# A change to a kernel

A Trainium2 kernel in Tile for eight cores. Each change is traced through the code before it is run; then its result is given, and at the end why.

## The inputs

From the reference program:

~~~python
kernel_name = 'mk_adaln_ffn_d2_seqx_r4_6b55d6'
~~~

The reference program's inputs, by name, type and shape, before any split over the cores:

~~~text
x: bfloat16 [16, 256, 512]
cond_2048: bfloat16 [16, 512]
L0_cond_rms_weight: bfloat16 [512]
L0_cond_Wk: bfloat16 [512, 512]
L0_cond_Wo: bfloat16 [512, 512]
L0_cond_ln_gamma: bfloat16 [512]
L0_cond_ln_beta: bfloat16 [512]
L0_ffn_w1: bfloat16 [2048, 512]
L0_ffn_w2: bfloat16 [2048, 512]
L0_ffn_w3: bfloat16 [512, 2048]
L1_ffn_Wr: bfloat16 [512, 8]
L1_ffn_We: bfloat16 [8, 512, 512]
L1_ffn_be: bfloat16 [8, 512]
~~~

## The kernel

This version passes the check below.

~~~python
from concourse import mybir
from concourse.masks import make_identity
F32 = mybir.dt.float32
BF16 = mybir.dt.bfloat16
F16 = mybir.dt.float16
U32 = mybir.dt.uint32
ALU = mybir.AluOpType
AF = mybir.ActivationFunctionType
AX = mybir.AxisListType
PE, DVE, ACT, POOL = mybir.EngineType.PE, mybir.EngineType.DVE, mybir.EngineType.Activation, mybir.EngineType.Pool
EIGHT = ("core_a", "core_b", "hbm")
GROUPS = [list(range(8))]
MAGIC = 1536.0
def input_shard_spec():
    return {
        "x": (EIGHT, None, None),
        "L0_ffn_w1": (EIGHT, None),
        "L0_ffn_w2": (EIGHT, None),
        "L0_ffn_w3": (None, EIGHT),
    }
class Sched:
    def __init__(self, free, rings):
        self.free = dict(free)
        self.rings = rings
        self.tasks = {}
    def add(self, name, eng, dur, fn, deps=(), prio=None, take=None, give=(), after=0.0):
        self.tasks[name] = dict(name=name, eng=eng, dur=dur, fn=fn, deps=list(deps), prio=prio, take=take,
                                give=[give] if isinstance(give, str) else list(give), after=after)
    def run(self, lat=0.12):
        ts = self.tasks
        users = {n: [] for n in ts}
        for t in ts.values():
            for d in t["deps"]:
                users[d].append(t["name"])
        def prio(n):
            t = ts[n]
            if t["prio"] is None:
                t["prio"] = min([prio(u) for u in users[n]], default=1e9) - 0.01
            return t["prio"]
        for n in ts:
            prio(n)
        givers = {}
        for t in ts.values():
            for k in t["give"]:
                givers.setdefault(k, []).append(t["name"])
        done, held = {}, {r: [] for r in self.rings}
        left = list(ts)
        while left:
            cand = {}
            for n in left:
                t = ts[n]
                if any(d not in done for d in t["deps"]):
                    continue
                est = max(self.free[t["eng"]], t["after"])
                for d in t["deps"]:
                    est = max(est, done[d] + (lat if ts[d]["eng"] != t["eng"] else (0.06 if t["eng"] != PE else 0.0)))
                if t["take"]:
                    ring, key = t["take"]
                    h = held[ring]
                    if len(h) >= self.rings[ring]:
                        old = givers[h[-self.rings[ring]]]
                        if any(g not in done for g in old):
                            continue
                        est = max(est, max(done[g] for g in old) + lat)
                cand.setdefault(t["eng"], []).append((est, t["prio"], n))
            assert cand, left
            best = None
            for e, c in cand.items():
                first = min(c)[0]
                pick = min((x for x in c if x[0] <= first + 0.15), key=lambda x: (x[1], x[0]))
                if best is None or pick[0] < best[0]:
                    best = pick
            est, _, n = best
            t = ts[n]
            t["fn"]()
            done[n] = est + t["dur"]
            self.free[t["eng"]] = done[n]
            if t["take"]:
                held[t["take"][0]].append(t["take"][1])
            left.remove(n)
        return done
def kernel(tc, ins, outs):
    nc = tc.nc
    x_d, cond_d = ins["x"], ins["cond_2048"]
    out_d = outs[0]
    V, S, G, T = nc.vector, nc.scalar, nc.gpsimd, nc.tensor
    with (
        tc.sbuf_pool(name="const", bufs=1) as cp,
        tc.sbuf_pool(name="work", bufs=2) as wp,
        tc.sbuf_pool(name="dual", bufs=2) as dp,
        tc.sbuf_pool(name="small", bufs=4) as sp,
        tc.psum_pool(name="pmm", bufs=4) as pmm,
        tc.psum_pool(name="ptr", bufs=2) as ptr,
        tc.psum_pool(name="pacc", bufs=2) as pacc,
    ):
        region = tc.manual_schedule(engines={PE, DVE, ACT, POOL})
        region.__enter__()
        st_cm = tc.sbuf_pool(name="start", bufs=1)
        stp = st_cm.__enter__()
        x_sb = cp.tile([128, 4, 512], BF16, name="x_sb")
        w12n = [stp.tile([128, 2, 512], BF16, name=f"w{k}n") for k in (1, 2)]
        w3n = stp.tile([128, 4, 256], BF16, name="w3n")
        wkn = stp.tile([128, 4, 512], BF16, name="wkn")
        won = stp.tile([128, 4, 512], BF16, name="won")
        condn = stp.tile([16, 512], BF16, name="condn")
        rmsn = stp.tile([4, 128], BF16, name="rmsn")
        gam = cp.tile([128, 512], BF16, name="gam")
        bet = cp.tile([128, 512], BF16, name="bet")
        wr = cp.tile([128, 4, 8], BF16, name="wr")
        be = cp.tile([8, 512], BF16, name="be")
        nc.sync.dma_start(out=x_sb[:], in_=x_d[:, :, :].rearrange("b (p t) c -> p b (t c)", t=2))
        nc.scalar.dma_start(out=condn[:], in_=cond_d[:, :])
        nc.scalar.dma_start(out=w12n[0][:], in_=ins["L0_ffn_w1"][:, :].rearrange("(j p) c -> p j c", p=128))
        nc.sync.dma_start(out=wkn[:], in_=ins["L0_cond_Wk"][:, :].rearrange("(a p) c -> p a c", p=128))
        nc.scalar.dma_start(out=w12n[1][:], in_=ins["L0_ffn_w2"][:, :].rearrange("(j p) c -> p j c", p=128))
        nc.sync.dma_start(out=rmsn[:], in_=ins["L0_cond_rms_weight"][:].rearrange("(a p) -> a p", p=128))
        nc.sync.dma_start(out=w3n[:], in_=ins["L0_ffn_w3"][:, :].rearrange("(a p) c -> p a c", p=128))
        nc.sync.dma_start(out=won[:], in_=ins["L0_cond_Wo"][:, :].rearrange("(a p) c -> p a c", p=128))
        nc.sync.dma_start(out=gam[:], in_=ins["L0_cond_ln_gamma"][:].partition_broadcast(128))
        nc.sync.dma_start(out=bet[:], in_=ins["L0_cond_ln_beta"][:].partition_broadcast(128))
        nc.sync.dma_start(out=wr[:], in_=ins["L1_ffn_Wr"][:, :].rearrange("(a p) e -> p a e", p=128))
        nc.sync.dma_start(out=be[:], in_=ins["L1_ffn_be"][:, :])
        sq = cp.tile([128, 512], BF16, name="sq")
        zb = stp.tile([128, 512], BF16, name="zb")
        V.memset(zb[:], 0.0)
        idb = cp.tile([128, 128], BF16, name="idb")
        make_identity(nc, idb[:])
        idh = cp.tile([128, 128], F16, name="idh")
        V.tensor_copy(idh[:], idb[:])
        id16 = cp.tile([16, 16], F32, name="id16")
        V.tensor_copy(id16[:], idb[0:16, 0:16])
        onesf = cp.tile([128, 128], F32, name="onesf")
        V.memset(onesf[:], 1.0)
        indf = cp.tile([128, 8], F32, name="indf")
        V.tensor_reduce(out=indf[:], in_=idb[:].rearrange("p (n k) -> p n k", k=16), axis=AX.X, op=ALU.add)
        ind = cp.tile([128, 8], BF16, name="ind")
        V.tensor_copy(ind[:], indf[:])
        mask2 = cp.tile([128, 64], BF16, name="mask2")
        V.tensor_tensor(out=mask2[:], in0=idb[:, 0:64], in1=idb[:, 64:128], op=ALU.add)
        iota8 = cp.tile([128, 8], F32, name="iota8")
        G.iota(iota8[:], pattern=[[1, 8]], base=0, channel_multiplier=0, allow_small_or_imprecise_dtypes=True)
        mhalf = cp.tile([128, 1], F32, name="mhalf")
        V.memset(mhalf[:], -0.5)
        coef = cp.tile([128, 8, 18], BF16, name="coef")
        V.memset(coef[:], 0.0)
        X = [cp.tile([128, 8, 136], BF16, name=f"X{b}") for b in range(2)]
        for b in range(2):
            V.memset(X[b][:, :, 0:8], 0.0)
        part = cp.tile([128, 3], F32, name="part")
        allpart = cp.tile([128, 8, 3], F32, name="allpart")
        w12 = [cp.tile([128, 8, 512], BF16, name=f"w12_{q}") for q in range(4)]
        w3 = [cp.tile([128, 8, 512], BF16, name=f"w3_{j}") for j in range(2)]
        sjs = [dp.tile([128, 2, 2, 4, 64], BF16, name="two") for j in range(2)]
        s12 = [sjs[q // 2][:, q % 2] for q in range(4)]
        s3 = [cp.tile([128, 512], BF16, name=f"s3_{j}") for j in range(2)]
        mw = cp.tile([128, 3], F32, name="mw")
        sw = cp.tile([128, 3], F32, name="sw")
        wq = [stp.tile([128, 2, 512], F16, name=f"wq{k}") for k in range(2)]
        w3q = stp.tile([128, 4, 256], F16, name="w3q")
        wkT = stp.tile([128, 4, 512], BF16, name="wkT")
        woT = stp.tile([128, 4, 512], BF16, name="woT")
        condT = cp.tile([128, 4, 16], F32, name="condT")
        qv = cp.tile([128, 4], F32, name="qv")
        W = cp.tile([128, 8, 18, 64], BF16, name="W")
        sent = {12: [], 13: []}
        def bcast(cc, i, dst, src):
            done = 12 if i < 7 else 13
            cc.remote_dma_broadcast_einops(dst, src, remote_sem=cc.sems[i], repeat="R p c -> S p R c", local_sem=cc.sems[done])
            sent[done].append(nc.gpsimd.remote_dma_broadcast_local_sem_inc)
        def transpose_half(src, dst, hp, copy):
            pt = ptr.tile([128, 8, 128], BF16, name="tr")
            for h2 in range(2):
                for a in range(4):
                    T.transpose(pt[:, h2 * 4 + a], src[:, a, (2 * hp + h2) * 128:(2 * hp + h2 + 1) * 128], idb[:])
            copy(dst[:, 2 * hp:2 * hp + 2].rearrange("p a c -> p (a c)"), pt[:].rearrange("p a c -> p (a c)"))
        def rstd_pow(out, in_):
            G.tensor_tensor(out=out, in0=in_, in1=mhalf[0:out.shape[0], :], op=ALU.pow)
        def conv_weights(g, eng=G):
            eng.tensor_tensor(out=W[:, g], in0=mask2[:].unsqueeze(1).to_broadcast([128, 18, 64]),
                            in1=coef[:, g].unsqueeze(2).to_broadcast([128, 18, 64]), op=ALU.mult)
        og = [cp.tile([128, 8, 512], BF16, name=f"og{t}") for t in range(4)]
        cc_cm = tc.collective(replica_groups=GROUPS, shared_outs=[allpart[:], *[w[:] for w in w12], *[w[:] for w in w3], *[g[:] for g in og]], sems=14)
        cc = cc_cm.__enter__()
        warm = pmm.tile([128, 512], F32, name="mm")
        def keep_warm(n):
            for _ in range(n):
                T.matmul(warm[:], lhsT=zb[:, 0:128], rhs=zb[:], start=True, stop=True)
        keep_warm(8)
        pbr = pacc.tile([128, 4, 16], F32, name="acc")
        for a in range(4):
            for b in range(2):
                for tt in range(2):
                    T.matmul(pbr[:, a, 8 * b:8 * b + 8], lhsT=x_sb[:, 2 * b + tt, a * 128:(a + 1) * 128], rhs=ind[:], start=(tt == 0), stop=(tt == 1))
        brf = stp.tile([128, 4, 16], F32, name="brf")
        V.tensor_copy(brf[:], pbr[:])
        br = stp.tile([128, 2, 4, 16], BF16, name="br")
        V.tensor_copy(br[:, 0], brf[:])
        V.tensor_tensor(out=br[:, 1], in0=brf[:], in1=br[:, 0], op=ALU.subtract)
        keep_warm(1)
        pcs = pacc.tile([128, 1024], BF16, name="acc")
        for a in range(4):
            T.transpose(pcs[:, a * 16:(a + 1) * 16], condn[:, a * 128:(a + 1) * 128], idb[0:16, 0:16])
        condn2 = woT[0:16, 2:4].rearrange("p a c -> p (a c)").rearrange("p (g s c) -> p g s c", g=8, s=2)
        for s in range(2):
            V.tensor_copy(condn2[:, :, s], condn[:].rearrange("p (g c) -> p g c", c=64))
        for g in range(8):
            T.transpose(pcs[:, 128 + 16 * g:144 + 16 * g], condn2[:, g].rearrange("p s c -> p (s c)"), idb[0:16, 0:16])
        V.tensor_copy(condT[:].rearrange("p a k -> p (a k)"), pcs[:, 0:64])
        taps = pcs[:, 128:256].rearrange("p (g k) -> p g k", k=16)
        V.tensor_copy(coef[0:64, :, 2:18], taps[0:64])
        V.tensor_copy(coef[64:128, :, 1:17], taps[64:128])
        conv_weights(0)
        conv_weights(1)
        S.activation(woT[:, 2 * 0:2 * 0 + 2], w12n[0][:], AF.Abs, accum_out=part[:, 0:1])
        transpose_half(wkn, wkT, 0, V.tensor_copy)
        transpose_half(wkn, wkT, 1, V.tensor_copy)
        S.activation(woT[:, 0:2], w12n[1][:], AF.Abs, accum_out=part[:, 1:2])
        V.tensor_reduce(out=part[:, 2:3], in_=w3n[:], axis=AX.XY, op=ALU.add, apply_absolute_value=True)
        bcast(cc, 0, allpart[:], part[:])
        pr = pacc.tile([128, 4], BF16, name="acc")
        T.transpose(pr[:], rmsn[:], idb[0:4, 0:4])
        keep_warm(3)
        V.tensor_tensor(out=qv[:], in0=pr[:], in1=condT[:, :, 1], op=ALU.mult)
        def project(wT):
            pk = pacc.tile([128, 4, 16], F32, name="acc")
            for kt in range(4):
                for i in range(2):
                    for a in range(4):
                        T.matmul(pk[:, kt], lhsT=wT[:, a, kt * 128:(kt + 1) * 128], rhs=br[:, i, a], start=(a + i == 0), stop=(a == 3 and i == 1))
            return pk
        pk = project(wkT)
        kqs = stp.tile([128, 2, 4, 16], F32, name="kqs")
        S.activation(kqs[:, 1], pk[:], AF.Square)
        V.tensor_tensor(out=kqs[:, 0], in0=pk[:], in1=qv[:].unsqueeze(2).to_broadcast([128, 4, 16]), op=ALU.mult)
        keep_warm(2)
        psc = pacc.tile([16, 2], F32, name="acc")
        for i in (1, 0):
            for kt in range(4):
                T.matmul(psc[:, i:i + 1], lhsT=kqs[:, i, kt], rhs=onesf[:, 0:1], start=(kt == 0), stop=(kt == 3))
        v16 = stp.tile([16, 3], F32, name="v16")
        V.tensor_scalar(out=v16[:, 0:1], in0=psc[:, 1:2], scalar1=1.0 / 512, scalar2=1e-6, op0=ALU.mult, op1=ALU.add)
        rstd_pow(v16[:, 1:2], v16[:, 0:1])
        V.tensor_tensor(out=v16[:, 2:3], in0=psc[:, 0:1], in1=v16[:, 1:2], op=ALU.mult)
        transpose_half(won, woT, 0, S.copy)
        transpose_half(won, woT, 1, V.tensor_copy)
        psb = pacc.tile([128, 16], F32, name="acc")
        T.matmul(psb[:], lhsT=v16[:, 2:3].to_broadcast([16, 128]), rhs=id16[:], start=True, stop=True)
        mx = stp.tile([128, 2], F32, name="mx")
        pb2 = psb[:].rearrange("p (b n) -> p b n", b=2)
        V.tensor_reduce(out=mx[:], in_=pb2, axis=AX.X, op=ALU.max)
        sc = stp.tile([128, 2, 8], F32, name="sc")
        V.tensor_tensor(out=sc[:], in0=pb2, in1=mx[:].unsqueeze(2).to_broadcast([128, 2, 8]), op=ALU.subtract)
        S.activation(sc[:], sc[:], AF.Exp)
        cc.wait_inc(cc.sems[0], 16, acquire=[allpart[:]])
        pm = pacc.tile([128, 24], F32, name="acc")
        T.matmul(pm[:], lhsT=onesf[:], rhs=allpart[:].rearrange("p r c -> p (r c)"), start=True, stop=True)
        V.tensor_reduce(out=mw[:], in_=pm[:].rearrange("p (r c) -> p c r", c=3), axis=AX.X, op=ALU.add)
        V.tensor_scalar(out=mw[:], in0=mw[:], scalar1=1.0 / (2048 * 512), scalar2=1e-5, op0=ALU.mult, op1=ALU.max)
        V.reciprocal(out=sw[:], in_=mw[:])
        def quant_w(dst, src, m):
            S.activation(dst, src, AF.Copy, scale=m, bias=MAGIC)
        def clip_w(dst):
            V.tensor_scalar(out=dst, in0=dst, scalar1=MAGIC - 1, scalar2=MAGIC + 1, op0=ALU.max, op1=ALU.min)
        for k in range(2):
            quant_w(wq[k][:, 0], w12n[k][:, 0], sw[:, k:k + 1])
        conv_weights(2)
        pP = project(woT)
        ssum = stp.tile([128, 2], F32, name="ssum")
        V.tensor_reduce(out=ssum[:], in_=sc[:], axis=AX.X, op=ALU.add)
        V.reciprocal(out=ssum[:], in_=ssum[:])
        at4 = stp.tile([128, 4, 16], F32, name="at4")
        V.tensor_tensor(out=at4[:], in0=pP[:], in1=sc[:].rearrange("p b n -> p (b n)").unsqueeze(1).to_broadcast([128, 4, 16]), op=ALU.mult)
        prf = stp.tile([128, 4, 2], F32, name="prf")
        V.tensor_reduce(out=prf[:], in_=at4[:].rearrange("p a (b n) -> p a b n", b=2), axis=AX.X, op=ALU.add)
        V.tensor_tensor(out=prf[:], in0=prf[:], in1=ssum[:].unsqueeze(1).to_broadcast([128, 4, 2]), op=ALU.mult)
        prh = stp.tile([128, 2, 4, 2], BF16, name="prh")
        V.tensor_copy(prh[:, 0], prf[:])
        V.tensor_tensor(out=prh[:, 1], in0=prf[:], in1=prh[:, 0], op=ALU.subtract)
        pproj = []
        def proj(b):
            pp = pacc.tile([128, 512], F32, name="acc")
            for a in range(4):
                for i in range(2):
                    T.matmul(pp[:, a * 128:(a + 1) * 128], lhsT=prh[:, i, a, b:b + 1].to_broadcast([128, 128]), rhs=idb[:], start=(i == 0), stop=(i == 1))
            pproj.append(pp)
        def trans12(j):
            for k in range(2):
                pt = ptr.tile([128, 8, 128], F16, name="tr")
                for it in range(4):
                    T.transpose(pt[:, it], wq[k][:, j, it * 128:(it + 1) * 128], idh[:])
                for u in range(2):
                    S.activation(s12[2 * j + u][:, k], pt[:, 0:4, u * 64:(u + 1) * 64], AF.Copy, bias=-MAGIC)
        def bcast12(j):
            for u in range(2):
                q = 2 * j + u
                bcast(cc, 1 + q, w12[q][:], s12[q].rearrange("p a b c -> p (a b c)"))
                cc.wait_inc(cc.sems[1 + q], 16, acquire=[w12[q][:]])
        w3_ready = {}
        def send3(j):
            pt = ptr.tile([128, 8, 128], F16, name="tr")
            for a in range(4):
                T.transpose(pt[:, a], w3q[:, a, j * 128:(j + 1) * 128], idh[:])
            return pt
        def send3_out(j, pt):
            w3_ready[j] = S.activation(s3[j][:], pt[:, 0:4].rearrange("p a b -> p (a b)"), AF.Copy, bias=-MAGIC)
            bcast(cc, 5 + j, w3[j][:], s3[j][:])
            cc.wait_inc(cc.sems[5 + j], 16, acquire=[w3[j][:]])
        def quant_v(ss, d, name):
            v = sp.tile([128, 1], F32, name=f"{name}_v")
            V.tensor_scalar(out=v[:], in0=ss, scalar1=1.0 / d, scalar2=1e-6, op0=ALU.mult, op1=ALU.add)
            r = sp.tile([128, 1], F32, name=f"{name}_r")
            rstd_pow(r[:], v[:])
            return r
        def quant_m(r, mxv, name):
            dq = sp.tile([128, 1], F32, name=f"{name}_dq")
            V.tensor_scalar(out=dq[:], in0=mxv, scalar1=r[:], scalar2=1e-5, op0=ALU.mult, op1=ALU.max)
            V.tensor_scalar(out=dq[:], in0=dq[:], scalar1=1.0 / 127, scalar2=None, op0=ALU.mult)
            qm = sp.tile([128, 1], F32, name=f"{name}_qm")
            V.reciprocal(out=qm[:], in_=dq[:])
            V.tensor_tensor(out=qm[:], in0=qm[:], in1=r[:], op=ALU.mult)
            return qm, dq
        xqT, dq_x, qxs = {}, {}, {}
        def norm(t):
            z = stp.tile([128, 512], F32, name="z0")
            V.tensor_tensor(out=z[:], in0=x_sb[:, t], in1=pproj[t // 2][:], op=ALU.add)
            yield
            st = stp.tile([128, 6], F32, name="st0")
            V.bn_stats(out=st[:], in_=z[:])
            mv = stp.tile([128, 2], F32, name="mv0")
            V.bn_aggr(out=mv[:], in_=st[:])
            ve = stp.tile([128, 1], F32, name="ve0")
            V.tensor_scalar(out=ve[:], in0=mv[:, 1:2], scalar1=1e-6, scalar2=None, op0=ALU.add)
            rs = stp.tile([128, 1], F32, name="rs0")
            rstd_pow(rs[:], ve[:])
            yield
            V.scalar_tensor_tensor(out=z[:], in0=z[:], scalar=mv[:, 0:1], in1=gam[:], op0=ALU.subtract, op1=ALU.mult)
            yield
            V.scalar_tensor_tensor(out=z[:], in0=z[:], scalar=rs[:], in1=bet[:], op0=ALU.mult, op1=ALU.add)
            mz = stp.tile([128, 1], F32, name="mz0")
            V.tensor_reduce(out=mz[:], in_=z[:], axis=AX.X, op=ALU.max, apply_absolute_value=True)
            ss = stp.tile([128, 1], F32, name="ss0")
            S.activation(sq[:], z[:], AF.Square, accum_out=ss[:])
            r = quant_v(ss[:], 512, "qx0")
            yield
            qm, dq = quant_m(r, mz[:], "qx0")
            qx = qxs[t] = wp.tile([128, 512], F16, name="qx")
            dd = dq_x[t] = cp.tile([128, 2], F32, name=f"dd{t}")
            V.tensor_scalar(out=qx[:], in0=z[:], scalar1=qm[:], scalar2=MAGIC, op0=ALU.mult, op1=ALU.add)
            V.tensor_tensor(out=dd[:], in0=dq[:].to_broadcast([128, 2]), in1=mw[:, 0:2], op=ALU.mult)
            yield
        npt = {}
        def norm_t(t, part=None):
            if part in (None, 0):
                npt[t] = ptr.tile([128, 8, 128], F16, name="tr")
                for a in range(4):
                    T.transpose(npt[t][:, a], qxs[t][:, a * 128:(a + 1) * 128], idh[:])
            if part in (None, 1):
                xqT[t] = cp.tile([128, 4, 128], BF16, name=f"xqT{t}")
                V.tensor_scalar(out=xqT[t][:], in0=npt[t][:, 0:4], scalar1=MAGIC + 127, scalar2=-MAGIC, op0=ALU.min, op1=ALU.add)
        dd_dummy = cp.tile([128, 1], F32, name="silu_probe")
        n0 = norm(0)
        clip_w(wq[0][:, 0])
        clip_w(wq[1][:, 0])
        proj(0)
        trans12(0)
        proj(1)
        keep_warm(6)
        bcast12(0)
        next(n0)
        pjs = cp.tile([128, 512], F32, name="pjs")
        S.copy(pjs[:], pproj[1][:])
        for k in range(2):
            quant_w(wq[k][:, 1], w12n[k][:, 1], sw[:, k:k + 1])
        next(n0)
        next(n0)
        next(n0)
        clip_w(wq[0][:, 1])
        clip_w(wq[1][:, 1])
        quant_w(w3q[:, 0:2], w3n[:, 0:2], sw[:, 2:3])
        quant_w(w3q[:, 2:4], w3n[:, 2:4], sw[:, 2:3])
        trans12(1)
        keep_warm(3)
        pp1, pproj[1] = pproj[1], pjs
        z2 = wp.tile([128, 512], F32, name="z", bufs=3)
        G.tensor_tensor(out=z2[:], in0=x_sb[:, 2], in1=pproj[1][:], op=ALU.add)
        next(n0)
        clip_w(w3q[:])
        norm_t(0, 0)
        bcast12(1)
        S.activation(dd_dummy[:], mhalf[:], AF.Silu)
        norm_t(0, 1)
        send3_out(0, send3(0))
        sched = Sched({PE: 22.4, DVE: 22.3, ACT: 23.5, POOL: 21.4},
                      {"pmm": 4, "ptr": 2, "pacc": 2, "sl": 2, "h": 2, "qh": 2, "hT": 2, "qx": 2, "z": 3, "acc": 2})
        add = sched.add
        pnum = {n: i for i, n in enumerate(
            "z1 u00 s3_1 u01 T1 u02 u03 u10 T2 u11 u12 dT00 dT01 u13 d00 d01 T3 u20 dT10 dT11 P0 u21 d10 d11 P1 u22 u23 u30 "
            "dT20 dT21 C00 C01 d20 d21 u31 P2 u32 rm0 rm1 u33 dT30 dT31 d30 d31 P3 gt0 be0 m00 m01 m02 m03 m04 m05 m06 m07 "
            "C10 C11 gt1 be1 rm2 rm3 m10 m11 m12 m13 m14 m15 m16 m17 gt2 gt3 be2 m20 m21 m22 m23 m24 m25 m26 m27 "
            "be3 m30 m31 m32 m33 m34 m35 m36 m37 n30 n31 n32 n33 n34 n35 n36 n37".split())}
        tl = {}
        x1 = cp.tile([128, 4, 512], BF16, name="x1")
        def small(name, n=1, dt=F32):
            tl[name] = cp.tile([128, n], dt, name=name)
            return tl[name]
        def lnq(t):
            p = lambda s: f"{s}{t}"
            st, mv, ve, rs = small(p("st"), 6), small(p("mv"), 2), small(p("ve")), small(p("rs"))
            nb, mz, ss, vx, rx, qm, dq = (small(p(k)) for k in ("nb", "mz", "ssx", "vx", "rx", "qm", "dq"))
            dd = dq_x[t] = small(p("dd"), 2)
            xqT[t] = cp.tile([128, 4, 128], BF16, name=p("xqT"))
            def zadd():
                z = tl[p("z")] = wp.tile([128, 512], F32, name="z", bufs=3)
                (V if t == 1 else G).tensor_tensor(out=z[:], in0=x_sb[:, t], in1=(pp0 if t == 1 else pjs)[:], op=ALU.add)
            def stats():
                V.bn_stats(out=st[:], in_=tl[p("z")][:])
                V.bn_aggr(out=mv[:], in_=st[:])
                V.tensor_scalar(out=ve[:], in0=mv[:, 1:2], scalar1=1e-6, scalar2=None, op0=ALU.add)
            if t == 2:
                tl["z2"] = z2
                add("st2", DVE, .85, stats, after=21.3)
                sched_held.append("z2")
            else:
                add(p("z"), DVE if t == 1 else POOL, .6 if t == 1 else 1.1, zadd, take=("z", p("z")))
                add(p("st"), DVE, .85, stats, [p("z")])
            add(p("pw"), POOL, .52, lambda: rstd_pow(rs[:], ve[:]), [p("st")])
            zz = lambda: tl[p("z")][:]
            if t == 1:
                add(p("g"), DVE, .67, lambda: V.scalar_tensor_tensor(out=zz(), in0=zz(), scalar=mv[:, 0:1], in1=gam[:], op0=ALU.subtract, op1=ALU.mult), [p("st")])
                add(p("b"), DVE, .67, lambda: V.scalar_tensor_tensor(out=zz(), in0=zz(), scalar=rs[:], in1=bet[:], op0=ALU.mult, op1=ALU.add), [p("g"), p("pw")])
            else:
                add(p("nb"), DVE, .13, lambda: V.tensor_scalar(out=nb[:], in0=mv[:, 0:1], scalar1=rs[:], scalar2=-1.0, op0=ALU.mult, op1=ALU.mult), [p("pw")])
                add(p("af"), ACT, .71, lambda: S.activation(zz(), zz(), AF.Identity, scale=rs[:], bias=nb[:]), [p("nb")])
                add(p("g"), POOL, 1.16, lambda: G.tensor_tensor(out=zz(), in0=zz(), in1=gam[:], op=ALU.mult), [p("af")])
                add(p("b"), POOL, 1.16, lambda: G.tensor_tensor(out=zz(), in0=zz(), in1=bet[:], op=ALU.add), [p("g")])
            add(p("mz"), DVE, .6, lambda: V.tensor_reduce(out=mz[:], in_=zz(), axis=AX.X, op=ALU.max, apply_absolute_value=True), [p("b")])
            add(p("sq"), ACT, .62, lambda: S.activation(sq[:], zz(), AF.Square, accum_out=ss[:]), [p("b")])
            rows(t, "x", ss, 512, vx, rx, mz, qm, dq, [p("sq")], [p("mz")], lambda: V.tensor_tensor(out=dd[:], in0=dq[:].to_broadcast([128, 2]), in1=mw[:, 0:2], op=ALU.mult))
            def qx(eng):
                q = tl[p("qx")] = wp.tile([128, 512], F16, name="qx")
                if eng is V:
                    V.tensor_scalar(out=q[:], in0=zz(), scalar1=qm[:], scalar2=MAGIC, op0=ALU.mult, op1=ALU.add)
                else:
                    S.activation(q[:], zz(), AF.Copy, scale=qm[:], bias=MAGIC)
            if t == 1:
                add(p("qx"), DVE, .4, lambda: qx(V), [p("xm")], take=("qx", p("qx")), give=p("z"))
            else:
                add(p("qx"), ACT, .62, lambda: qx(S), [p("xm")], take=("qx", p("qx")), give=p("z"))
            def tr():
                pt = tl[p("T")] = ptr.tile([128, 8, 128], F16, name="tr")
                for a in range(4):
                    T.transpose(pt[:, a], tl[p("qx")][:, a * 128:(a + 1) * 128], idh[:])
            add(p("T"), PE, .27, tr, [p("qx")], pnum[p("T")], take=("ptr", p("T")), give=p("qx"))
            add(p("xq"), DVE, .33, lambda: V.tensor_scalar(out=xqT[t][:], in0=tl[p("T")][:, 0:4], scalar1=MAGIC + 127, scalar2=-MAGIC, op0=ALU.min, op1=ALU.add), [p("T")], give=p("T"))
        def rows(t, k, ss, d, v, r, mx, qm, dq, dep_ss, dep_mx, more):
            p = lambda s: f"{k}{s}{t}" if s != "m" else f"{k}m{t}"
            def first():
                V.tensor_scalar(out=v[:], in0=ss[:], scalar1=1.0 / d, scalar2=1e-6, op0=ALU.mult, op1=ALU.add)
            def second():
                V.tensor_scalar(out=dq[:], in0=mx[:], scalar1=r[:], scalar2=1e-5, op0=ALU.mult, op1=ALU.max)
                V.tensor_scalar(out=dq[:], in0=dq[:], scalar1=1.0 / 127, scalar2=None, op0=ALU.mult)
                V.reciprocal(out=qm[:], in_=dq[:])
                V.tensor_tensor(out=qm[:], in0=qm[:], in1=r[:], op=ALU.mult)
                more()
            nm = lambda s: f"{s}{t}" if k == "" else f"{k}{s}{t}"
            add(nm("v"), DVE, .07, first, dep_ss)
            add(nm("r"), POOL, .52, lambda: rstd_pow(r[:], v[:]), [nm("v")])
            add(f"{k}m{t}", DVE, .8, second, [nm("r")] + dep_mx)
        hs, qhs, hTs, pys = {}, {}, {}, {}
        def unit(t, q):
            n = f"{t}{q}"
            j, u = q // 2, q % 2
            wv = w12[q][:].rearrange("p r (w i v) -> p r w i v", w=2, i=4)
            def mm(w):
                ps = tl[f"{'ab'[w]}{n}"] = pmm.tile([128, 512], F32, name="mm")
                for a in range(4):
                    T.matmul(ps[:], lhsT=xqT[t][:, a], rhs=wv[:, :, w, a], start=(a == 0), stop=(a == 3))
            dep = [f"xq{t}"] if t else []
            aft = {2: 24.6, 3: 26.2}.get(q, 0) if t == 0 else 0
            add(f"ua{n}", PE, 1.05, lambda: mm(0), dep, pnum[f"u{n}"], take=("pmm", f"pa{n}"), after=aft)
            add(f"ub{n}", PE, 1.05, lambda: mm(1), [f"ua{n}"], pnum[f"u{n}"], take=("pmm", f"pb{n}"))
            def silu():
                sl = tl[f"sl{n}"] = wp.tile([128, 512], F32, name="sl")
                S.activation(sl[:], tl[f"a{n}"][:], AF.Silu, scale=dq_x[t][:, 0:1])
            def mul():
                if q == 0:
                    hs[t] = wp.tile([128, 2, 2, 512], BF16, name="h")
                V.scalar_tensor_tensor(out=hs[t][:, j, u], in0=tl[f"b{n}"][:], scalar=dq_x[t][:, 1:2], in1=tl[f"sl{n}"][:], op0=ALU.mult, op1=ALU.mult)
            pr = pnum[f"u{n}"] + 1.5
            add(f"si{n}", ACT, .57, silu, [f"ua{n}"], pr, take=("sl", f"sl{n}"), give=f"pa{n}")
            add(f"h{n}", DVE, .67, mul, [f"si{n}", f"ub{n}"] + ([f"h{t}0"] if q else []), pr, take=("h", f"hh{t}") if q == 0 else None, give=[f"pb{n}", f"sl{n}"])
            add(f"mx{n}", DVE, .6, lambda: V.tensor_reduce(out=tl[f"mx4{t}"][:, q:q + 1], in_=hs[t][:, j, u], axis=AX.X, op=ALU.max, apply_absolute_value=True), [f"h{n}"])
            add(f"sq{n}", ACT, .62, lambda: S.activation(sq[:], hs[t][:, j, u], AF.Square, accum_out=tl[f"ss4{t}"][:, q:q + 1]), [f"h{n}"])
        def down(t):
            mx4, ss4, ssh, mh = small(f"mx4{t}", 4), small(f"ss4{t}", 4), small(f"ssh{t}"), small(f"mh{t}")
            vh, rh, qm, dq, dy = (small(f"{k}{t}") for k in ("vh", "rh", "qmh", "dqh", "dy"))
            add(f"hss{t}", DVE, .2, lambda: V.tensor_reduce(out=ssh[:], in_=ss4[:], axis=AX.X, op=ALU.add), [f"sq{t}{q}" for q in range(4)])
            add(f"hmx{t}", DVE, .07, lambda: V.tensor_reduce(out=mh[:], in_=mx4[:], axis=AX.X, op=ALU.max), [f"mx{t}{q}" for q in range(4)])
            rows(t, "h", ssh, 2048, vh, rh, mh, qm, dq, [f"hss{t}"], [f"hmx{t}"], lambda: V.tensor_tensor(out=dy[:], in0=dq[:], in1=mw[:, 2:3], op=ALU.mult))
            def quant(j):
                if j == 0:
                    qhs[t] = wp.tile([128, 2, 8, 2, 64], F16, name="qh")
                V.tensor_scalar(out=qhs[t][:, j].rearrange("p r u v -> p u r v"), in0=hs[t][:, j].rearrange("p u (r v) -> p u r v", r=8),
                                scalar1=qm[:], scalar2=MAGIC, op0=ALU.mult, op1=ALU.add)
            def tr(j):
                pt = tl[f"dT{t}{j}"] = ptr.tile([128, 8, 128], F16, name="tr")
                for r in range(8):
                    T.transpose(pt[:, r], qhs[t][:, j, r].rearrange("p u v -> p (u v)"), idh[:])
            def ev(j):
                if j == 0:
                    hTs[t] = wp.tile([128, 2, 8, 128], BF16, name="hT")
                V.tensor_scalar(out=hTs[t][:, j], in0=tl[f"dT{t}{j}"][:], scalar1=MAGIC + 127, scalar2=-MAGIC, op0=ALU.min, op1=ALU.add)
            def mm(j):
                if j == 0:
                    pys[t] = pacc.tile([128, 512], F32, name="acc")
                for r in range(8):
                    T.matmul(pys[t][:], lhsT=hTs[t][:, j, r], rhs=w3[j][:, r], start=(j + r == 0), stop=(j == 1 and r == 7))
            for j in range(2):
                add(f"q{t}{j}", DVE, .4, lambda j=j: quant(j), [f"hm{t}"] + ([f"q{t}0"] if j else []), take=None if j else ("qh", f"qh{t}"), give=f"hh{t}")
                add(f"dT{t}{j}", PE, .53, lambda j=j: tr(j), [f"q{t}{j}"], pnum[f"dT{t}{j}"], take=("ptr", f"dT{t}{j}"), give=f"qh{t}")
                add(f"hT{t}{j}", DVE, .6, lambda j=j: ev(j), [f"dT{t}{j}"] + ([f"hT{t}0"] if j else []), take=None if j else ("hT", f"hT{t}"), give=f"dT{t}{j}")
                add(f"d{t}{j}", PE, 2.1, lambda j=j: mm(j), [f"hT{t}{j}", "s3o1"] + ([f"d{t}0"] if j else []), pnum[f"d{t}{j}"], take=None if j else ("pacc", f"py{t}"), give=f"hT{t}", after=36.0)
            add(f"x{t}", DVE, .67, lambda: V.scalar_tensor_tensor(out=x1[:, t], in0=pys[t][:], scalar=dy[:], in1=x_sb[:, t], op0=ALU.mult, op1=ALU.add), [f"d{t}1"], give=f"py{t}")
            b, tt = t // 2, t % 2
            def phase():
                pt = tl[f"P{t}"] = ptr.tile([128, 8, 128], BF16, name="tr")
                for g in range(8):
                    T.transpose(pt[64 * tt:64 * tt + 64, g], x1[:, t, g * 64:(g + 1) * 64], idb[:])
            add(f"P{t}", PE, .55, phase, [f"x{t}"], pnum[f"P{t}"], take=("ptr", f"P{t}"))
            add(f"X{t}", ACT, .9, lambda: S.copy(X[b][64 * tt:64 * tt + 64, :, 8:136], tl[f"P{t}"][64 * tt:64 * tt + 64]), [f"P{t}"], give=f"P{t}")
        xcs, gts, gTs = {}, {}, {}
        def conv(b):
            def mm(half):
                if half == 0:
                    xcs[b] = dp.tile([128, 4, 2, 128], BF16, name="two")
                pc = tl[f"C{b}{half}"] = pmm.tile([128, 4, 128], F32, name="mm")
                for gg in range(4):
                    g = 4 * half + gg
                    for d in range(9):
                        T.matmul(pc[:, gg], lhsT=W[:, g, 16 - 2 * d:18 - 2 * d].rearrange("p s c -> p (s c)"),
                                 rhs=X[b][:, g, 8 - d:136 - d], start=(d == 0), stop=(d == 8))
            def ev(half, s, g2):
                pv = tl[f"C{b}{half}"][:].rearrange("p (a g) c -> p a g c", g=2)
                o = xcs[b][64 * g2:64 * g2 + 64, 2 * half:2 * half + 2, s]
                i = pv[64 * (1 - s):64 * (1 - s) + 64, :, g2]
                if (g2 + s) % 2 == 0:
                    S.copy(o, i)
                else:
                    V.tensor_copy(o, i)
            for half in range(2):
                add(f"C{b}{half}", PE, 2.33, lambda half=half: mm(half), [f"X{2 * b}", f"X{2 * b + 1}", "wait12"] + [f"W{g}b" for g in range(3, 4 + 4 * half)],
                    pnum[f"C{b}{half}"], take=("pmm", f"pc{b}{half}"))
                for s in range(2):
                    for g2 in range(2):
                        add(f"xc{b}{half}{s}{g2}", ACT if (g2 + s) % 2 == 0 else DVE, .27 if (g2 + s) % 2 == 0 else .33,
                            lambda a=(half, s, g2): ev(*a), [f"C{b}{half}"], give=f"pc{b}{half}")
        def xc_done(t):
            return [f"xc{t // 2}{half}{t % 2}{g2}" for half in range(2) for g2 in range(2)]
        def route(t):
            lg, v8, gi, dl, th, g1 = small(f"lg{t}", 8), small(f"v8{t}", 8), small(f"gi{t}", 4), small(f"dl{t}"), small(f"th{t}"), small(f"g1{t}", 8)
            i8, gb = small(f"i8{t}", 8, U32), small(f"gb{t}", 8, BF16)
            gt = gts[t] = small(f"gt{t}", 8)
            def mm():
                pl = tl[f"pl{t}"] = pacc.tile([128, 8], F32, name="acc")
                for a in range(4):
                    T.matmul(pl[:], lhsT=xcs[t // 2][:, a, t % 2], rhs=wr[:, a], start=(a == 0), stop=(a == 3))
            def one():
                V.tensor_copy(lg[:], tl[f"pl{t}"][:])
                V.max(out=v8[:], in_=lg[:])
                V.tensor_tensor(out=dl[:], in0=v8[:, 0:1], in1=v8[:, 1:2], op=ALU.subtract)
            def two():
                V.max_index(out=i8[:], in_max=v8[:], in_values=lg[:])
                V.tensor_copy(gi[:, 0:2], i8[:, 0:2])
                V.tensor_scalar(out=gi[:, 2:3], in0=th[:], scalar1=0.5, scalar2=0.5, op0=ALU.mult, op1=ALU.add)
                V.tensor_scalar(out=gi[:, 3:4], in0=th[:], scalar1=-0.5, scalar2=0.5, op0=ALU.mult, op1=ALU.add)
                V.tensor_scalar(out=g1[:], in0=iota8[:], scalar1=gi[:, 0:1], scalar2=gi[:, 2:3], op0=ALU.is_equal, op1=ALU.mult)
                V.tensor_scalar(out=gt[:], in0=iota8[:], scalar1=gi[:, 1:2], scalar2=gi[:, 3:4], op0=ALU.is_equal, op1=ALU.mult)
                V.tensor_tensor(out=gt[:], in0=gt[:], in1=g1[:], op=ALU.add)
                V.tensor_copy(gb[:], gt[:])
            add(f"rm{t}", PE, .1, mm, xc_done(t), pnum[f"rm{t}"], take=("pacc", f"pl{t}"))
            add(f"r1{t}", DVE, .45, one, [f"rm{t}"], give=f"pl{t}")
            add(f"th{t}", ACT, .1, lambda: S.activation(th[:], dl[:], AF.Tanh, scale=0.5), [f"r1{t}"])
            add(f"r2{t}", DVE, 1.2, two, [f"th{t}"])
            def gate():
                pg = tl[f"pg{t}"] = ptr.tile([8, 128], BF16, name="tr")
                T.transpose(pg[:], gb[:], idb[:])
            def gate_copy():
                V.tensor_copy(gTs[t][:], tl[f"pg{t}"][:])
            gTs[t] = cp.tile([8, 128], BF16, name=f"gT{t}")
            add(f"gt{t}", PE, .17, gate, [f"r2{t}"], pnum[f"gt{t}"], take=("ptr", f"pg{t}"))
            add(f"gT{t}", DVE, .13, gate_copy, [f"gt{t}"], give=f"pg{t}")
        accs = {}
        def moe(t):
            o = x_sb[:, t]
            def bias():
                pb = tl[f"be{t}"] = pacc.tile([128, 512], F32, name="acc")
                T.matmul(pb[:], lhsT=gTs[t][:], rhs=be[:], start=True, stop=True)
            add(f"be{t}", PE, .27, bias, [f"gT{t}"], pnum[f"be{t}"], take=("pacc", f"pb{t}"))
            def start():
                accs[t] = wp.tile([128, 512], F32, name="acc")
                V.tensor_tensor(out=accs[t][:], in0=tl[f"be{t}"][:], in1=x1[:, t], op=ALU.add)
            add(f"e{t}", DVE, .62, start, [f"be{t}", f"x{t}"], take=("acc", f"acc{t}"), give=f"pb{t}")
            halves = [("m", slice(0, 512))] if t < 3 else [("m", slice(0, 256)), ("n", slice(256, 512))]
            for k, c in halves:
                w = c.stop - c.start
                prev = f"e{t}"
                for e in range(8):
                    def mm(e=e, k=k, c=c, w=w):
                        pe = tl[f"{k}{t}{e}"] = pmm.tile([128, w], F32, name="mm")
                        for a in range(4):
                            T.matmul(pe[:], lhsT=xcs[t // 2][:, a, t % 2], rhs=we[e][:, a, c], start=(a == 0), stop=(a == 3))
                    def ev(e=e, k=k, c=c):
                        acc = accs[t]
                        V.scalar_tensor_tensor(out=(o[:, c] if e == 7 else acc[:, c]), in0=tl[f"{k}{t}{e}"][:], scalar=gts[t][:, e:e + 1],
                                               in1=acc[:, c], op0=ALU.mult, op1=ALU.add)
                    add(f"{k}{t}{e}", PE, 1.05 * w / 512, mm, xc_done(t) + ["we"], pnum[f"{k}{t}{e}"], take=("pmm", f"{k}p{t}{e}"), after=38.5 + 1.6 * e)
                    add(f"{k}e{t}{e}", DVE, .66 if w == 512 else .4, ev, [f"{k}{t}{e}", prev, f"r2{t}"], pnum[f"{k}{t}{e}"] + 1.5, give=[f"{k}p{t}{e}", f"acc{t}"])
                    prev = f"{k}e{t}{e}"
                i = 7 + t + (k == "n")
                add(f"out{t}{k}", POOL, .1, lambda i=i, c=c: bcast(cc, i, og[t][:, :, c], o[:, c]), [prev], pnum[f"{k}{t}7"])
        def s3_1():
            tl["s3"] = send3(1)
        add("s3_1", PE, .27, s3_1, [], pnum["s3_1"], take=("ptr", "s3"))
        add("s3o1", ACT, .48, lambda: send3_out(1, tl["s3"]), ["s3_1"], pnum["s3_1"], give="s3")
        later = {}
        we = []
        def load_experts():
            st_cm.__exit__(None, None, None)
            later["we"] = tc.sbuf_pool(name="experts", bufs=1)
            wep = later["we"].__enter__()
            for e in range(8):
                w = wep.tile([128, 4, 512], BF16, name=f"we{e}")
                we.append(w)
                ld = nc.sync.dma_start(out=w[:], in_=ins["L1_ffn_We"][e].rearrange("(a p) f -> p a f", p=128))
                tc.add_manual_dep(ld.ins, w3_ready[1].ins.name, mybir.DependencyInfo(mybir.DependencyClass.Sync, mybir.DependencyReason.DATA), reason="expert loads follow the weight exchange")
        SP = "sync"
        sched.free[SP] = 0.0
        add("we", SP, .1, load_experts, ["s3o1"])
        sched_held = []
        pp0 = pproj[0]
        for t in (1, 2, 3):
            lnq(t)
        for t in range(4):
            down(t)
            for q in range(4):
                unit(t, q)
        for g in range(3, 8):
            for k, sl in (("a", slice(0, 9)), ("b", slice(9, 18))):
                def build(g=g, sl=sl):
                    G.tensor_tensor(out=W[:, g, sl], in0=mask2[:].unsqueeze(1).to_broadcast([128, 9, 64]),
                                    in1=coef[:, g, sl].unsqueeze(2).to_broadcast([128, 9, 64]), op=ALU.mult)
                add(f"W{g}{k}", POOL, 1.06, build, [f"W{g}a"] if k == "b" else ([f"W{g - 1}b"] if g > 3 else []), 20 + g, after=38.5)
        def wait12():
            cc.wait_inc(cc.sems[12], sum(sent[12]), acquire_for_writing=[part[:], *[v[:] for v in sjs], *[v[:] for v in s3]], block_collective=True)
        add("wait12", POOL, .05, wait12, ["s3o1"], 25, after=44.0)
        for b in range(2):
            conv(b)
        for t in range(4):
            route(t)
            moe(t)
        sched.run()
        def store(i, t, c=slice(0, 512)):
            b, tt = t // 2, t % 2
            cc.wait_inc(cc.sems[i], 16, acquire=[og[t][:, :, c]])
            nc.sync.dma_start(out=out_d[:, :, c].rearrange("(r b) (p q) c -> b q p r c", b=2, q=2)[b, tt], in_=og[t][:, :, c])
        for t in range(3):
            store(7 + t, t)
        store(7 + 3, 3, slice(0, 256))
        store(7 + 4, 3, slice(256, 512))
        cc.wait_inc(cc.sems[13], sum(sent[13]), block_collective=True)
        cc_cm.__exit__(None, None, None)
        later["we"].__exit__(None, None, None)
        region.__exit__(None, None, None)
~~~

## The check

Each version is built for the chip and then run in the instruction-level simulator with its race detector on. The run must end, and the outputs must be finite and agree with the reference within bounds. A version can fail by a data race, a semaphore race, a deadlock, NaN or inf, wrong values, a read of memory that it has not written, or a refusal by the build. The simulator fills memory that was never written with NaN and refuses most reads of bytes that still belong to an earlier tile. Tile gives a tile its slot at its first write; tiles of one tag take their slots in the order in which the code first writes them, while other ready work may be reordered; a deadlock over slots is found when the kernel is built. The race detector takes semaphore waits and drains, with what follows from them, as order. Queue order serves between TensorE's matmuls and transposes, except in the row-tile case below; on another engine it does not order a compute instruction's write after an earlier compute instruction's read, whatever the distance. It also counts as data races, when nothing orders them, two engines on one PSUM bank and 32-partition quadrant, reads included; two matmuls from different row tiles of one tiling mode into one bank and quadrant; and two Pool instructions in which different Q7 cores both read or both write the same 16 partitions, the cores being counted from each operand's start partition. A wait on an engine's compute instruction covers its earlier compute instructions. Most reads of SBUF or PSUM bytes last written under another tensor's name are refused, padding included.

## Change 1, to the kernel above

~~~diff
--- before.py
+++ after.py
@@ -1,5 +1,7 @@
 from concourse import mybir
+from concourse.libnrt import PhysicalAddress, logical_to_physical_core_id
 from concourse.masks import make_identity
+from concourse.replica_groups import get_dma_mask_from_physical
 F32 = mybir.dt.float32
 BF16 = mybir.dt.bfloat16
 F16 = mybir.dt.float16
@@ -589,9 +591,22 @@
             gTs[t] = cp.tile([8, 128], BF16, name=f"gT{t}")
             add(f"gt{t}", PE, .17, gate, [f"r2{t}"], pnum[f"gt{t}"], take=("ptr", f"pg{t}"))
             add(f"gT{t}", DVE, .13, gate_copy, [f"gt{t}"], give=f"pg{t}")
+        def gather(cc, i, t, c):
+            for arm in tc.SwitchCoreId([POOL], n=128):
+                r = arm.logical % 8
+                phys = [logical_to_physical_core_id(arm.logical - r + k, arm.node_id_4, trn_type="TRN2") for k in range(8)]
+                masks = [get_dma_mask_from_physical(p, phys[0]) for p in phys]
+                if r:
+                    pa = PhysicalAddress.from_phys(phys[0], node_id=arm.node_id_4)
+                    cc.remote_dma(og[t][:, r, c], og[t][:, 0, c], remote_sem=cc.sems[i], local_sem=cc.sems[13],
+                                  pid=pa.pnc, routing_id=pa.rid, dma_engine_mask=masks[r])
+                    sent13[i] = bin(masks[r]).count("1")
+                else:
+                    cc.wait_inc(cc.sems[i], sum(bin(m).count("1") for m in masks[1:]), acquire=[og[t][:, :, c]])
+        sent13 = {}
         accs = {}
         def moe(t):
-            o = x_sb[:, t]
+            o = og[t][:, 0]
             def bias():
                 pb = tl[f"be{t}"] = pacc.tile([128, 512], F32, name="acc")
                 T.matmul(pb[:], lhsT=gTs[t][:], rhs=be[:], start=True, stop=True)
@@ -617,7 +632,7 @@
                     add(f"{k}e{t}{e}", DVE, .66 if w == 512 else .4, ev, [f"{k}{t}{e}", prev, f"r2{t}"], pnum[f"{k}{t}{e}"] + 1.5, give=[f"{k}p{t}{e}", f"acc{t}"])
                     prev = f"{k}e{t}{e}"
                 i = 7 + t + (k == "n")
-                add(f"out{t}{k}", POOL, .1, lambda i=i, c=c: bcast(cc, i, og[t][:, :, c], o[:, c]), [prev], pnum[f"{k}{t}7"])
+                add(f"out{t}{k}", POOL, .1, lambda i=i, c=c: gather(cc, i, t, c), [prev], pnum[f"{k}{t}7"])
         def s3_1():
             tl["s3"] = send3(1)
         add("s3_1", PE, .27, s3_1, [], pnum["s3_1"], take=("ptr", "s3"))
@@ -661,13 +676,11 @@
         sched.run()
         def store(i, t, c=slice(0, 512)):
             b, tt = t // 2, t % 2
-            cc.wait_inc(cc.sems[i], 16, acquire=[og[t][:, :, c]])
             nc.sync.dma_start(out=out_d[:, :, c].rearrange("(r b) (p q) c -> b q p r c", b=2, q=2)[b, tt], in_=og[t][:, :, c])
         for t in range(3):
             store(7 + t, t)
         store(7 + 3, 3, slice(0, 256))
         store(7 + 4, 3, slice(256, 512))
-        cc.wait_inc(cc.sems[13], sum(sent[13]), block_collective=True)
         cc_cm.__exit__(None, None, None)
         later["we"].__exit__(None, None, None)
         region.__exit__(None, None, None)
~~~

### Trace

1. The diff, hunk by hunk.
 - Imports add `PhysicalAddress`, `logical_to_physical_core_id` and `get_dma_mask_from_physical`.
 - A new `gather(cc, i, t, c)` runs in `tc.SwitchCoreId([POOL], n=128)`. It touches `og[t]`, semaphores 7 to 11 as remote ones and semaphore 13 as the local one, and fills a new dict `sent13`.
 - In `moe`, `o` moves from `x_sb[:, t]` to `og[t][:, 0]`.
 - The `out{t}{k}` task calls `gather` in place of `bcast`.
 - `store` loses `cc.wait_inc(cc.sems[i], 16, acquire=[og[t][:, :, c]])`.
 - The tail loses `cc.wait_inc(cc.sems[13], sum(sent[13]), block_collective=True)`.

2. The new output operand. `o[:, c]` is the output of the e == 7 `V.scalar_tensor_tensor`. `og[t]` is `[128, 8, 512]` BF16 in SBUF, so `og[t][:, 0]` is `[128, 512]` BF16, the same shape and dtype as `x_sb[:, t]`. The output starts at partition 0, and the inputs are a PSUM tile and an F32 SBUF accumulator. The operand is legal for the Vector engine. No space is added, since `og` already existed.

3. Does anything still need the value that used to be put into `x_sb[:, t]`? The residual read of `x_sb[:, t]` is in task `x{t}`, before the experts, and `moe` reads `x1[:, t]` in `start`. Nothing after e == 7 reads `x_sb`. This place is closed by `in1=x1[:, t]`.

4. Trips of `gather` by hand. For t = 0, 1, 2 there is one call with c = 0:512 and i = 7, 8, 9. For t = 3 there are two: k = "m", i = 10, c = 0:256, and k = "n", i = 11, c = 256:512. Five semaphores 7 to 11 result, all below the 14 allocated, and none is reused.
 Arm logical 0: r = 0, so the arm holds only `cc.wait_inc(cc.sems[i], sum(...masks[1:]), acquire=[og[t][:, :, c]])`.
 Arm logical 3: r = 3, the arm sends `og[t][:, 0, c]` to address `og[t][:, 3, c]` on `phys[0]`.
 Arm logical 7: r = 7, it sends to `og[t][:, 7, c]`.
 Destinations are disjoint, rows 1 to 7, and row 0 of the receiver is its own vector result.

5. Does the receiver's count match the senders? Each sender r uses `dma_engine_mask=masks[r]`, and the receiver sums the bits of `masks[1:]`, where each mask is computed from the same `p` and `phys[0]`. With one increment per selected engine the sums agree by construction. How `remote_dma` counts increments under a mask lies in code not printed, so this is left there without a fault.

6. Order on core 0 between the remote writes and its own vector write. Remote writes go to rows 1 to 7 and the Vector write goes to row 0, so no bytes coincide. Before this change row 0 was among the bytes written by the broadcast; now it is local. The later store of row 0 follows a local write that Tile tracks. On core 0 rows 1 to 7 are acquired in the switch before the store. No fault on core 0 here.

7. The removed waits, one at a time. In the former kernel every core waited on `cc.sems[i]` for 16 with `acquire=[og[t][:, :, c]]` before reading all eight rows. Now that wait exists only in the `else` arm, r == 0. Which cores execute the store? `store` stands outside the switch and has no core condition: `nc.sync.dma_start(out=..., in_=og[t][:, :, c])` is traced for all cores.

8. So what stands in rows 1 to 7 of `og[0]` on core 3 when its store runs? The local writers of `og[0]` on that core are the Vector write to row 0 and nothing else. The `remote_dma` names `og[t][:, 3, c]` as destination, but `pid` and `routing_id` are those of `phys[0]`, so the bytes land in core 0's memory. No core sends to core 3: every arm with r > 0 targets `phys[0]`, and arm 0 sends nothing. No memset of `og` appears, and `cp` has `bufs=1` with its own bytes per name.
 Rows 1 to 7, 7 × 512 × 2 = 7168 bytes per partition, are therefore never written on core 3, and its store reads all eight rows, including them. The same holds on cores 1, 2, 4, 5, 6 and 7, for t = 0 to 3, and no schedule changes it. Those bytes are the simulator's NaN fill, and they go into `out_d` on those seven cores.

9. Could that read be harmless because only core 0's output counts? The printed code gives shards for inputs only, and the former broadcast built the full result on every core. Which cores' outputs are compared is not printed. Most reads of unwritten memory are a failure in themselves under the check, whatever follows with the value.

10. The removed tail wait. Each sender still passes `local_sem=cc.sems[13]`, and `sent13[i]` is stored but never read. The list `sent[13]` would also be empty now, as `bcast` is called only with i from 0 to 6. Hence nothing waits for sends to finish reading `og[t][:, 0, c]`, nor for increments of semaphore 13, before `cc_cm.__exit__`. The Trainium skill's DMA page says that only the full completion count tells that the data has moved, so a sender can reach the exit with its increments outstanding. If the exit clears or hands back semaphore 13, that is an unordered increment. The exit's code is not shown, and also unseen is whether the builder demands a `block_collective` wait; this is a second hazard, later than the stores' reads.

11. Does the removal also break the sender's data? Row 0 is written once per column range, and nothing writes it after the send, so the pending read of row 0 is not overwritten. The `we` pool exit frees other bytes.

12. Can the switch deadlock? Core 0's Pool queue blocks at the i = 7 wait while its peers finish tile 0. The Pool work ahead for core 0 is `rstd_pow` and `W` builds, all issued before this task or independent of peers' progress. The peers do not wait for core 0 after `wait12`, so the wait is met. No cycle is visible.

13. Weighing. Certain on every schedule is the store on the seven non-root cores reading rows 1 to 7 of `og[t]`, which no one writes there. The missing drain on semaphore 13 is possible and comes later; NaN in an output is the consequence of the same read rather than a separate cause. A pass would need the check to ignore those seven cores' reads altogether. The forecast is a failure by a read of never-written memory.

Verdict before the run: it reads memory that it has not written, or goes out of bounds (chance of passing: 14 in 100).

### Result

The version read memory that it had not written, or went out of bounds.

~~~text
concourse.bass_interp.WorkerFailure: Worker process crashed during simulation: 2 (exit code 1), 3 (exit code 1), 4 (exit code 1), 5 (exit code 1), 6 (exit code 1), 7 (exit code 1), 8 (exit code 1)
Worker 2 raised RuntimeError: Attempt to read data for sbuf tensor og0_196 (id: 54) accessed memory that's partially uninitialized
(The other workers' errors are in this exception's `raised`, and on stderr.)
~~~

## Trying a fix

Steps 7 and 8 found the fault: the store read rows 1 to 7 on every core but the gather's root. `og0_196` is `og[0]`, and the failing workers 2 to 8 fit the seven sending cores. The store has to run only where rows arrive, so it joins the r == 0 arm. The unannounced count of step 10 is mended too.

~~~diff
--- before.py
+++ after.py
@@ -602,6 +602,10 @@
                                   pid=pa.pnc, routing_id=pa.rid, dma_engine_mask=masks[r])
                     sent13[i] = bin(masks[r]).count("1")
+                    if len(sent13) == 5:
+                        cc.wait_inc(cc.sems[13], 5 * sent13[i], block_collective=True)
                 else:
-                    cc.wait_inc(cc.sems[i], sum(bin(m).count("1") for m in masks[1:]), acquire=[og[t][:, :, c]])
+                    cc.wait_inc(cc.sems[i], sum(bin(m).count("1") for m in masks[1:]), acquire=[og[t][:, 1:8, c]])
+                    b, tt = t // 2, t % 2
+                    G.dma_start(out=out_d[:, :, c].rearrange("(r b) (p q) c -> b q p r c", b=2, q=2)[b, tt], in_=og[t][:, :, c])
         sent13 = {}
         accs = {}
@@ -675,11 +679,4 @@
             moe(t)
         sched.run()
-        def store(i, t, c=slice(0, 512)):
-            b, tt = t // 2, t % 2
-            nc.sync.dma_start(out=out_d[:, :, c].rearrange("(r b) (p q) c -> b q p r c", b=2, q=2)[b, tt], in_=og[t][:, :, c])
-        for t in range(3):
-            store(7 + t, t)
-        store(7 + 3, 3, slice(0, 256))
-        store(7 + 4, 3, slice(256, 512))
         cc_cm.__exit__(None, None, None)
         later["we"].__exit__(None, None, None)
~~~

Only the root now reads all eight rows: row 0 after its Vector write, rows 1 to 7 after the arm's count. The store is issued by Pool, the engine the switch names. Each sender waits once, at its fifth call, for five sends' increments. Risks: the seven other outputs stay unwritten and may be compared, and the count under a mask rests on code not printed; a wrong one would deadlock. A pass is somewhat likelier than not. Chance of passing: 58 in 100.

The patched version passed the check.

The pass confirms that a store in the r == 0 arm cures the fault in the simulator; the patched version was not run on a chip. Seven cores now leave `out_d` unwritten, so those outputs are evidently not compared. Rows `1:8` and the wait on semaphore 13 were not tested alone. "read rows 1 to 7 on every core but the gather's root": the root's store reads them too, but there it waits for the count of the arm. "a wrong one would deadlock": only too high a count would.

## Why change 1 failed

The check refuses most reads of memory never written, this store's among them, and a remote write fills bytes only on the core that it addresses. Before change 1 the broadcast filled all eight rows on every core, and `acquire=[og[t][:, :, c]]` made each store wait for them. With change 1 a chip would copy whatever those rows held into `out_d` on the seven sending cores (not run); as those outputs are evidently not compared, only the checker objects to this read; the missing wait on semaphore 13 is a separate matter.

The trace in hindsight. The forecast was right. Steps 7 and 8 decided it.
Step 12 is false in "Core 0's Pool queue blocks at the i = 7 wait": without `block_collective=True`, `cc.wait_inc` only declares a count and holds no engine; later accesses to `og[t][:, :, c]` on that core wait. After the switch, the join pads the count on the cores whose arm declared none, so their stores were not held for data that never comes. The step's list of Pool work also leaves out the `lnq` tasks `z3`, `g2`, `g3`, `b2` and `b3`.
Step 8 is false in "and they go into `out_d`": the simulator refused the read, so nothing from it was stored, and the NaN in an output that step 13 names did not arise either. Its 7 × 512 × 2 = 7168 bytes recounts correctly.
Step 5 rested on an unprinted rule for mask counts; the patched version keeps that sum and passed.
Step 9 left open which outputs are compared; the patched version passed with seven cores storing nothing.
Step 10's second fault, no wait on semaphore 13, was not reached. The patched version does not have it: at its fifth call each sender waits for `5 * sent13[i]` with `block_collective=True`. Whether the check would have refused the version without that wait was not shown.

To carry over. When a broadcast to all cores becomes a gather to one, check each later read that every core still executes, and ask which core writes each row of it.
